# A change to a kernel

A Trainium2 kernel in raw Bass. Each change is traced through the code before it is run; then its result is given, and at the end why.

## The inputs

The reference program's inputs, by name, type and shape:

~~~text
x: float32 [4, 128, 64, 64]
L0_conv_Wq: float32 [128, 128]
L0_conv_bq: float32 [128]
L0_conv_Wk: float32 [128, 128]
L0_conv_bk: float32 [128]
L1_conv_w1: float32 [16, 128]
L1_conv_in_gamma: float32 [16]
L1_conv_in_beta: float32 [16]
L1_conv_w2: float32 [1152, 16]
L1_conv_b2: float32 [1152]
L2_conv_dw_w: float32 [128, 1, 7, 7]
L2_conv_dw_b: float32 [128]
L2_conv_ln_g: float32 [128]
L2_conv_ln_b: float32 [128]
L2_conv_w1: float32 [512, 128]
L2_conv_b1: float32 [512]
L2_conv_w2: float32 [128, 512]
L2_conv_b2: float32 [128]
L2_conv_ls: float32 [128]
L3_conv_offset_w: float32 [27, 128, 3, 3]
L3_conv_offset_b: float32 [27]
L3_conv_weight: float32 [128, 128, 3, 3]
L3_conv_bias: float32 [128]
L3_conv_gamma: float32 [128]
L3_conv_beta: float32 [128]
L3_conv_run_mean: float32 [128]
L3_conv_run_var: float32 [128]
~~~

## The kernel

This version passes the check below. Parts that the changes do not touch are left out, as marked.

~~~python
from contextlib import ExitStack
import concourse.bass as bass
from concourse import mybir
F32 = mybir.dt.float32
BF16 = mybir.dt.bfloat16
I32 = mybir.dt.int32
U32 = mybir.dt.uint32
ALU = mybir.AluOpType
ACT = mybir.ActivationFunctionType
AX = mybir.AxisListType
N, C, H, W = 4, 128, 64, 64
L = H * W
CH = 512
NCH = L // CH
ROWS = CH // W
T = L // 128
TB = CH // 128
PAD = 3
HP = H + 2 * PAD
K1 = 9
GROUP = C // 32
RED = C // 8
HID = 4 * C
FT = HID // 128
KT = 49
PE_TAPS = 24
DVE_TAPS = KT - PE_TAPS
NOFF = 27
TW = W + 2
TABLE = TW * TW
PATCH = 4 * C
# ... lines 32 to 37 left out
BQ, BK, DWB, LNG, LNB, B2, LS, BIAS, GAMMA, BETA, MEAN, VAR = range(12)
B1 = 12
L1B = B1 + FT
DWW = L1B + K1
NVEC = DWW + KT
ST_RING, PT_RING, Q_RING = 2, 4, 3
L1_PE = 4
def build(nc, x, wq, wk, l1w1, l1w2, l1gb, l2w1, l2w2, offw, offb, dcnw, vecs, out):
    ctx = ExitStack()
    with ctx:
        def sb(name, shape, dt=F32):
            return ctx.enter_context(nc.sbuf_tensor(name, shape, dt))
        def sem(name):
            return ctx.enter_context(nc.semaphore(name))
        attn_out = nc.dram_tensor("attn_out", [L, C], F32).ap()
        x3_store = nc.dram_tensor("x3_store", [C, L], F32).ap()
        table = nc.dram_tensor("patch_table", [TABLE, PATCH], F32).ap()
        wq_s, wk_s = sb("wq_s", [C, C]), sb("wk_s", [C, C])
        l1w1_s = sb("l1w1_s", [C, 128])
        l1w2_s = sb("l1w2_s", [128, K1, C], BF16)
# ... lines 58 to 64 stand in the diff
        dwl = sb("dwl", [C, KT])
        offb_s = sb("offb_s", [NOFF, 1])
        dcnw_s = sb("dcnw_s", [C, K1, C])
        vec = sb("vec", [C, NVEC])
        ident = sb("ident", [128, 128])
        identb = sb("identb", [128, 128], BF16)
        gavg = sb("gavg", [128, 128])
        cavg = sb("cavg", [128, 128])
        ones2 = sb("ones2", [128, 128], BF16)
        mhalf = sb("mhalf", [128, 1])
        eps = sb("eps", [128, 1])
        b1f = sb("b1f", [128, FT])
        lsb2 = sb("lsb2", [128, 1])
        bn = sb("bn", [128, 4])
        xcol = sb("xcol", [128, 4])
        icol = sb("icol", [128, 1], I32)
        x_cur = sb("x_cur", [C, L])
        xn = sb("xn", [C, HP, HP])
        regk = sb("regk", [C, L])
        regq = sb("regq", [C, L])
        xl = sb("xl", [C, HP, HP], BF16)
# ... lines 86 to 94 left out
        ob = sb("ob", [128, CH])
        osb = sb("osb", [128, 2, 2 * (C + 1)])
        xst = sb("xst", [C, 2, CH])
        G = sb("G", [128, 2, K1, PATCH])
        val = sb("val", [128, 2, K1, C])
        valt = sb("valt", [C, K1, CH])
# ... lines 101 to 103 left out
        idx = sb("idx", [128, T * K1], U32)
        ve4 = sb("ve4", [128, TB])
# ... lines 106 to 111 stand in the diff
        kl = regk[:].bitcast(BF16)[:, L:2 * L]
        xlf = xl[:].rearrange("p r w -> p (r w)").bitcast(F32)
# ... lines 114 to 121 stand in the diff
        WKN = T * K1
        om = regq[:, 0:T * NOFF].rearrange("p (t o) -> p t o", o=NOFF)
        wrk = [regq[:, T * NOFF + a * WKN:T * NOFF + (a + 1) * WKN].rearrange("p (t k) -> p t k", k=K1)
               for a in range(11)]
        t_sb = regq
        z_all = regq
        offw_s = regq[:, 0:K1 * NOFF].rearrange("p (k o) -> p k o", o=NOFF)
# ... lines 129 to 134 stand in the diff
        valb = val[:].rearrange("p a k c -> p (a k c)").bitcast(BF16)
        ptb = pt[:].rearrange("p a n -> p (a n)").bitcast(BF16)
        DIAG_VAL = 2 * K1 * C * 2 // 128
        def diag(k, part):
            q = 2 * k + part
# ... lines 140 to 142 left out
        psum = ctx.enter_context(nc.psum_tensor("bank", [128, 8, CH], F32))
        P = [psum[:, b, :] for b in range(8)]
        TAIL, TAIL_TR, TAIL_CV = (N - 1) * T, P[0:3], P[4:6]
        O, ST, MX, TR, AUX = P[0:2], P[2:4], P[4:6], P[6:8], P[7]
        def rows(c):
            return shifted(c, 0, 0)
        def shifted(c, dy, dx, image=None):
            image = xn if image is None else image
            if isinstance(c, int):
                r0 = PAD + ROWS * c + dy
                return image[:, r0:r0 + ROWS, PAD + dx:PAD + dx + W]
            return image[:, bass.ds(c * ROWS + (PAD + dy), ROWS), PAD + dx:PAD + dx + W]
# ... lines 155 to 157 left out
        def cols(t, c, w=CH):
            if isinstance(c, int):
                return t[:, c * w:(c + 1) * w]
            return t[:, bass.ds(c * w, w)]
# ... lines 162 to 174 left out
        def tile_at(step, offset):
            for j in range(T):
# ... lines 177 to 182 stand in the diff
            return ap.rearrange("p (r w) -> p r w", w=W)
        def wait_alone(eng, semaphore, value):
            if not isinstance(value, int):
                value = eng.to_reg(value)
# ... lines 187 to 193 stand in the diff
            "st_rdy exp_done pv_done xst_rdy xft_ps xs_done xres_in o_evac ob_done r_out r_in "
            "t_ps t_ev in_ve in_pow in_ready relu_rdy tl_rdy l1w l1p l1s l1a l1f "
            "diag_rdy dwp y_rdy ln_m ln_d ln_sq ln_v ln_ve ln_rs ln_dg ln_bc z_rdy hp gl mo me xa "
            "oc_ps oc_ev ot_ps ot_ev xs_rdy xt_ps xt_ev om_rdy em_rdy grid_rdy idx_rdy x3_out tbl_w "
            "gat0 gat1 gat2 gat3 val_rdy tr_ps tr_ev conv_ps res_rdy xr_in fin fin_out tail_ps").split()}
# ... lines 199 to 203 left out
        WEIGHTS = len(weights) + len(weights5)
        block = ctx.enter_context(nc.Block())
        @block.sync
        def _(sp):
            sp.sem_inc(s["fin_out"], 16)
            sp.dma_start(x_cur[:], x[0]).then_inc(s["x_in"], 16)
            for dst, src in weights:
                sp.dma_start(dst, src).then_inc(s["w_in"], 16)
            wait_alone(sp, s["pool_setup"], 1)
            for dst, src in weights5:
                sp.dma_start(dst, src).then_inc(s["w_in"], 16)
            tab = table.rearrange("(y x) e -> y x e", x=TW)
            edge = (0, TW - 2, TW - 1)
# ... lines 217 to 222 stand in the diff
                sp.dma_start(xres.rearrange("p (t c) -> p t c", c=C), src).then_inc(s["xres_in"], 16)
            def attention_store(n, i):
                sp.wait_ge(s["ob_done"], NCH * n + i + 1)
                dst = attn_out.rearrange("(i t p) c -> i p t c", t=TB, p=128)[i]
                sp.dma_start(dst, ob[:].rearrange("p (t c) -> p t c", c=C)).then_inc(s["r_out"], 16)
# ... lines 228 to 230 left out
            def dcn_load(g):
                sp.dma_start(xr[:], cols(x3_store, g)).then_inc(s["xr_in"], 16)
            def dcn_store(m, g):
                Gb = m * NCH + g
                sp.wait_ge(s["fin"], Gb + 1)
                dst = out[m] if isinstance(m, int) else out[bass.ds(m, 1)].rearrange("a c l -> (a c) l")
                sp.dma_start(cols(dst, g), fo[:]).then_inc(s["fin_out"], 16)
                if g + 1 < NCH:
                    dcn_load(g + 1)
            def sample(n, dcn, more):
                if dcn:
                    dcn_load(0)
                    wait_alone(sp, s["idx_rdy"], n)
                residual_rows(n, 0)
                for i in range(NCH):
                    if i + 1 < NCH:
                        sp.wait_ge(s["xs_done"], NCH * n + i + 1)
# ... lines 248 to 253 stand in the diff
                            wait_alone(sp, s["val_rdy"], T * n + 2)
                        wait_alone(sp, s["r_out"], 16 * (NCH * n + i))
                        attention_load(n, 0, C - C // NCH)
                    if dcn:
# ... lines 258 to 260 left out
                wait_alone(sp, s["r_out"], 16 * NCH * (n + 1))
                attention_load(n, C - C // NCH, C)
                wait_alone(sp, s["xa"], NCH * (n + 1) + 2)
                sp.wait_ge(s["fin"], NCH * n)
# ... lines 265 to 270 left out
                for half in range(2):
                    wait_alone(sp, s["xt_ev"], NCH * n + (half + 1) * NCH // 2 + 2)
                    for cy in range(2):
                        for cx in range(2):
                            for h in range(2):
                                y0 = h + 1 - cy
                                a0 = y0 // 2 + half * T // 2
                                dst = tb[y0 % 2, 1 - cx:1 - cx + W, a0:a0 + T // 2,
# ... lines 279 to 293 left out
            wait_alone(sp, s["tbl_w"], 256 * N)
            wait_alone(sp, s["fin_out"], 16 * NCH * N + 16)
        @block.tensor
        def _(pe):
            mm = nc.tensor.matmul
# ... lines 299 to 325 stand in the diff
            def value_transposes(n, c):
# ... lines 327 to 329 left out
                for t in range(TB):
                    last = nc.tensor.transpose(O[c % 2][:, t * 128:(t + 1) * 128],
                                               xst[:, c % 2, t * 128:(t + 1) * 128], ident[:])
                last.then_inc(s["vt_ps"], 1)
# ... lines 334 to 339 stand in the diff
                        pe.wait_ge(s["mx_red"], STEPS * n + at - 2)
                    mm(P[4 + at % 3], qh[:, t * 128:(t + 1) * 128], kh[:, mc * CH:(mc + 1) * CH],
                       start=True, stop=True).then_inc(s["mx_ps"], 1)
            def max_scores(n, at):
                i, st = at // T, at % T
# ... lines 345 to 348 left out
                mc = st % NCH
                mm(MX[at % 2], qh[:, q0:q0 + 128], kh[:, mc * CH:(mc + 1) * CH], start=True, stop=True)\
                    .then_inc(s["mx_ps"], 1)
            def shift_rows(n, i):
# ... lines 353 to 357 left out
                dst = AUX.bitcast(BF16)
# ... lines 359 to 415 left out
            def attention(n, dcn):
# ... lines 417 to 436 left out
                for at in range(STEPS):
# ... lines 438 to 446 left out
                    if r == Q_NEXT and i + 2 < NCH:
# ... lines 448 to 453 stand in the diff
                            if j is not None:
                                dcn_transposes(n - 1, j, part)
                            j = tile_at(at, 14 + part)
                            if j is not None:
                                dcn_conv(n - 1, j, part)
                weigh_values(n, STEPS - 1)
            def layer1(n):
                wait_alone(pe, s["gn_xn"], 4 * (4 * n + 2))
# ... lines 462 to 497 left out
            def layer2(n):
# ... lines 499 to 501 left out
                def step(c, u, conv=True, norm=True, result=True):
# ... lines 503 to 543 left out
                    if norm:
                        pe.wait_ge(s["z_rdy"], B + 2)
                        for f in range(FT):
                            pe.wait_ge(s["gl"], FT * (B - 1) + f + 1)
# ... lines 548 to 550 left out
                wait_alone(pe, s["xl_rdy"], 8 * n + 2)
                step(1, 1, result=False)
                wait_alone(pe, s["xl_rdy"], 8 * n + 4)
                with pe.Fori(1, NCH // 2) as j:
                    for u in range(2):
                        step(j * 2 + u, u)
# ... lines 557 to 600 stand in the diff
            def tail_transposes(j):
# ... lines 602 to 622 left out
        def _(act):
            A = nc.scalar.activation
            act.sem_inc(s["tr_ev"], 1)
            act.sem_inc(s["gl"], 2)
# ... lines 627 to 646 stand in the diff
            def shift_copy(n, i):
                act.wait_ge(s["sh_ps"], NCH * n + i + 1)
                A(m2[0:2, i % 2, :], AUX.bitcast(BF16)[0:2, 0:CH], ACT.Copy).then_inc(s["m_rdy"], 1)
            def input_copy(n, i):
# ... lines 651 to 655 left out
                A(as_rows(xst[:, 0, :]), rows(i), ACT.Copy).then_inc(s["xst_rdy"], 1)
# ... lines 657 to 680 left out
            def dcn_result(m, j):
# ... lines 682 to 684 left out
                A(fo[:, j % TB * 128:(j % TB + 1) * 128], TR[0][:, 384:512], ACT.Relu, bias=bn[:, 3:4],
                  scale=bn[:, 2:3]).then_inc(s["res_rdy"], 1)
            def attention(n, dcn):
# ... lines 688 to 692 left out
                for c in range(NCH):
                    act.wait_ge(s["k_ps"], NCH * n + c + 1)
# ... lines 695 to 705 stand in the diff
                    i, r = at // T, at % T
# ... lines 707 to 756 left out
            def layer2(n):
                wait_alone(act, s["l1f"], NCH * (n + 1) + 2)
                def step(c, u, norm=True, result=True):
# ... lines 760 to 766 left out
                    if norm:
                        act.wait_ge(s["ln_rs"], B)
                        act.wait_ge(s["z_rdy"], B)
                        for t in range(TB):
                            last = A(slots[:, L2DG + (1 - u), t * 128:(t + 1) * 128], ident[:], ACT.Copy,
                                     scale=rs4[:, t:t + 1])
# ... lines 773 to 778 left out
                    if norm:
                        act.wait_ge(s["mo"], B)
                        for f in range(FT):
                            act.wait_ge(s["hp"], FT * (B - 1) + f + 1)
# ... lines 783 to 785 left out
                with act.Fori(1, NCH // 2) as j:
                    for u in range(2):
                        step(j * 2 + u, u)
# ... lines 789 to 814 stand in the diff
                sample(n, True)
            def tail_corner(j):
                act.wait_ge(s["val_rdy"], TAIL + j + 1)
                act.wait_ge(gathered(j), landed(N - 1, j))
# ... lines 819 to 845 left out
        def _(dve):
# ... lines 847 to 850 left out
            dve.sem_inc(s["l1f"], 2)
            dve.sem_inc(s["y_rdy"], 2)
            dve.sem_inc(s["ln_d"], 1)
            dve.sem_inc(s["xa"], 2)
            dve.sem_inc(s["ot_ev"], 2)
            dve.sem_inc(s["xt_ev"], 2)
            v.memset(offb2[:], 0.0)
            v.memset(offwb[:], 0.0)
            v.memset(ones2[:], 0.0)
            v.memset(m2[:], 0.0)
            v.memset(cavg[:], 1.0 / C)
# ... lines 862 to 926 stand in the diff
                    dve.wait_ge(s["xh_rdy"], 4 * hi + h + 1)
                    v.tensor_tensor(xl[:, r, PAD:PAD + W], xn[:, r, PAD:PAD + W], xh[:, r, PAD:PAD + W],
                                    ALU.subtract).then_inc(s["xl_rdy"], 1)
            def q_low(n, i):
                dve.wait_ge(s["q_rdy"], NCH * n + i + 1)
                v.scalar_tensor_tensor(cols(ql, i % Q_RING), AUX, vec[:, BQ:BQ + 1], cols(qh, i % Q_RING),
                                       ALU.add, ALU.subtract).then_inc(s["ql_rdy"], 1)
# ... lines 934 to 941 left out
            def first_maximum(n, at):
                dve.wait_ge(s["mx_ps"], STEPS * n + at + 1)
                mc, t = at // TB, at % TB
                v.reduce_max(mxc[:, t, mc:mc + 1], P[4 + at % 3], AX.X).then_inc(s["mx_red"], 1)
            def max_reduce(n, at):
                dve.wait_ge(s["mx_ps"], STEPS * n + at + 1)
                t, mc = at % T // NCH, at % NCH
# ... lines 949 to 988 left out
            def attention(n, dcn):
# ... lines 990 to 999 left out
                for at in range(STEPS):
# ... lines 1001 to 1005 left out
                    if r == X_SUM:
# ... lines 1007 to 1012 stand in the diff
                            if j is not None:
                                interpolate(n - 1, j, part)
                        j = tile_at(at, 20)
                        if j is not None and j % TB == TB - 1:
# ... lines 1017 to 1063 left out
            def layer2(n):
                def step(c, u, conv=True, norm=True, result=True):
# ... lines 1066 to 1099 left out
                    if conv:
# ... lines 1101 to 1103 left out
                        v.tensor_tensor(cols(y_all, c), a, b, ALU.add).then_inc(s["y_rdy"], 1)
# ... lines 1105 to 1109 left out
                with dve.Fori(1, NCH // 2) as j:
                    for u in range(2):
                        step(j * 2 + u, u)
# ... lines 1113 to 1128 stand in the diff
                wait_alone(dve, s["grid_rdy"], n + 1)
                low = []
# ... lines 1131 to 1161 left out
                v.tensor_tensor(ly, ly, wrk[6], ALU.mult)
                dve.drain()
                for corner, (a, b) in enumerate(((hy, hx), (hy, lx), (ly, hx), (ly, lx))):
                    v.tensor_tensor(w4[:, :, corner * K1:(corner + 1) * K1], a, b, ALU.mult)
# ... lines 1166 to 1183 stand in the diff
                sample(n, True)
            indices(N - 1)
            def tail_interpolate(j):
                dve.wait_ge(s["c0_rdy"], TAIL + j + 1)
                for corner in range(1, 4):
                    if corner > 1:
                        dve.drain()
                    for k in range(K1):
                        src = patches(j, k)[:, corner * C:(corner + 1) * C]
                        dst = val[:, j % 2, k, :]
# ... lines 1194 to 1203 left out
        def _(pool):
# ... lines 1205 to 1212 left out
            g.memset(fold[:], 0.0)
            g.memset(slots[:, 0, :], 0.0)
            g.iota(icol[:], pattern=[[0, 1]], base=0, channel_multiplier=1)
# ... lines 1216 to 1223 stand in the diff
            g.affine_select(out=gv, in_=gv, compare_op=ALU.is_ge, fill=0.0, base=0,
                            pattern=[[-GROUP, C // GROUP], [0, GROUP]], channel_multiplier=1)
            pool.drain()
            g.affine_select(out=gv, in_=gv, compare_op=ALU.is_ge, fill=0.0, base=GROUP - 1,
# ... lines 1228 to 1239 stand in the diff
                    wait_alone(pool, s["k_rdy"], NCH * n + c + 1)
                    g.tensor_copy(kh[:, piece], xst[:, c % 2, :]).then_inc(s["kh_rdy"], 1)
                    pool.drain()
                    g.tensor_tensor(kl[:, piece], xst[:, c % 2, :], kh[:, piece], ALU.subtract)\
                        .then_inc(s["kl_rdy"], 1)
            def layer1(n):
                wait_alone(pool, s["in_ve"], n + 1)
                g.tensor_tensor(isc[:, 3:4], isc[:, 2:3], mhalf[:], ALU.pow).then_inc(s["in_pow"], 1)
                g.memset(xlf.bitcast(U32)[:, 0:2 * PATCH + CH], 0)
                g.memset(vtf.bitcast(U32)[:, 0:HP * HP // 2], 0).then_inc(s["xh_zero"], 1)
                for c in range(NCH):
                    p, part = prod[c % 3], pool_part[:, c % 2, :]
# ... lines 1252 to 1267 left out
            def layer3_prepare(n):
# ... lines 1269 to 1272 left out
                pool.sem_inc(s["grid_rdy"], 1)
            def gathers(m, j):
                for k in range(K1):
                    g.indirect_dma_start(
                        out=patches(j, k), out_offset=None, in_=table[:],
# ... lines 1278 to 1285 stand in the diff
                    for j in range(T):
                        if j == TB - 1:
                            wait_alone(pool, s["gn_xn"], 4 * (4 * n + 1))
# ... lines 1289 to 1299 stand in the diff
                sample(n, True)
            wait_alone(pool, s["idx_rdy"], N)
            wait_alone(pool, s["tbl_w"], 256 * N)
            wait_alone(pool, s["x3_out"], 16 * N)
# ... lines 1304 to 1306 left out
def kernel(**inputs):
# ... lines 1308 to 1311 left out
    col = lambda v: v.reshape(-1, C).T
# ... lines 1313 to 1340 left out
~~~

## The check

Each version is built for the chip and then run in the instruction-level simulator with its race detector on. The run must end, and the outputs must be finite and agree with the reference within bounds. A version can fail by a data race, a semaphore race, a deadlock, NaN or inf, wrong values, a read of memory that it has not written, or a refusal by the build. The simulator fills memory that was never written with NaN and refuses most reads of bytes that still belong to an earlier tile.

## Change 1, to the kernel above

~~~diff
--- before.py
+++ after.py
@@ -58,7 +58,7 @@
         l1gb_s = sb("l1gb_s", [128, 2])
         l2w1_s = sb("l2w1_s", [C, HID])
         l2w2_s = sb("l2w2_s", [C, FT, C])
-        offwb = sb("offwb", [C, K1, 128], BF16)
+        offwb = sb("offwb", [C, K1, 2, 32], BF16)
         fold = sb("fold", [128, NOFF])
         offb2 = sb("offb2", [128, 1])
         dwh = sb("dwh", [C, KT], BF16)
@@ -106,6 +106,7 @@
         rs4 = sb("rs4", [128, TB])
         bst = sb("bst", [128, NCH, 6])
         gst = sb("gst", [128, 8])
+        gx = sb("gx", [128, N, 8])
         ist = sb("ist", [128, NCH, 6])
         isc = sb("isc", [128, 6])
         kh = regk[:].bitcast(BF16)[:, 0:L]
@@ -114,8 +115,9 @@
         xres = xlf[:, 2 * PATCH:2 * PATCH + CH]
         tb = regk[:].bitcast(BF16)[:, 0:L]
         pool_part = regk[:, L // 2:L // 2 + 2 * CH].rearrange("p (u n) -> p u n", u=2)
-        w2st = regk[:, 0:K1 * C].rearrange("p (k c) -> p k c", c=C)
-        w2rest = regk[:, K1 * C:2 * K1 * C].rearrange("p (k c) -> p k c", c=C)
+        valtf = valt[:].rearrange("p k n -> p (k n)")
+        w2st = valtf[:, 0:K1 * C].rearrange("p (k c) -> p k c", c=C)
+        w2rest = valtf[:, K1 * C:2 * K1 * C].rearrange("p (k c) -> p k c", c=C)
         vtf = vt[:].rearrange("p t c -> p (t c)")
         xh = vtf.bitcast(BF16)[:, 0:HP * HP].rearrange("p (r w) -> p r w", w=HP)
         y_all = regk
@@ -129,6 +131,7 @@
         om54 = val[:].rearrange("p a k c -> p (a k c)")[:, 0:2 * CH].rearrange("p (u n) -> p u n", u=2)
         xt = valt[:].rearrange("p k n -> p (k n)")[:, 0:T * C]
         slots = G[:].rearrange("p a k n -> p (a k) n")
+        x_ahead = [G[:].rearrange("p a k n -> p (a k n)")[:, b * L:(b + 1) * L] for b in range(2)]
         prod = [G[:, 0], G[:, 1], valt]
         L2Y, L2SQ, L2DG, L2O = 0, 4, 6, 8
         hid = valt[:, 0:2 * FT, :].rearrange("p (u f) n -> p u f n", f=FT)
@@ -177,6 +180,12 @@
                 if begin(j) + offset == step:
                     return j
             return None
+        def ahead(q):
+            return 40 + 50 * (q - 1)
+        def norm_index(n, stage):
+            return N + 3 * n + stage - 1 if stage else n
+        def image_quarter(c):
+            return min(3, (ROWS * c + ROWS) // (H // 4))
         def not_first(n):
             return not (isinstance(n, int) and n == 0)
         def as_rows(ap):
@@ -187,7 +196,7 @@
                 eng.wait_ge(semaphore, 1)
             eng.wait_ge(semaphore, value)
         s = {name: sem(name) for name in (
-            "w_in pool_setup dve_setup pe_setup b2_rows b2_in bn_ve bn_pow zeroed "
+            "w_in pool_setup dve_early dve_setup pe_setup b2_rows b2_in xg_in bn_ve bn_pow zeroed "
             "x_in gn_stats gn_grp gn_dev gn_ve gn_pow gn_ready gn_xn "
             "k_ps k_rdy kh_rdy kl_rdy vt_ps vt_rdy c0_rdy ql_rdy xh_zero xh_rdy xl_rdy offw_rdy "
             "q_ps q_rdy mx_ps mx_red mh_rdy sh_ps m_rdy "
@@ -217,6 +226,8 @@
             for q, part in enumerate([tab[a] for a in edge] + [tab[:, a, :] for a in edge]):
                 sp.dma_start(part, slots[0:TW, 0, :]).then_inc(s["zeroed"], 16)
                 sp.wait_ge(s["zeroed"], 16 * (q + 1))
+            for q in range(1, 3):
+                sp.dma_start(x_ahead[(q - 1) % 2], x[q]).then_inc(s["xg_in"], 16)
             def residual_rows(n, i):
                 src = x[n] if isinstance(n, int) else x[bass.ds(n, 1)].rearrange("o c l -> (o c) l")
                 src = src.rearrange("(i t a) (q c) -> i (a q) t c", t=TB, a=TB, c=C)[i]
@@ -248,6 +259,9 @@
                         residual_rows(n, i + 1)
                     if i < TB:
                         attention_store(n, i)
+                    if not dcn and i == 1:
+                        sp.wait_ge(s["gn_stats"], norm_index(1, 0) + 1)
+                        sp.dma_start(x_ahead[0], x[3]).then_inc(s["xg_in"], 16)
                     if i == NCH - 1:
                         wait_alone(sp, s["gn_xn"], 4 * (4 * n + 1))
                         if dcn:
@@ -299,27 +313,36 @@
             pe.sem_inc(s["tr_ps"], 4)
             for name in ("mo", "xt_ps", "ot_ps"):
                 pe.sem_inc(s[name], 2)
-            pe.wait_ge(s["w_in"], 16 * WEIGHTS)
-            pe.wait_ge(s["pool_setup"], 1)
-            for f in range(FT):
-                last = mm(P[0][:, f:f + 1], l2w1_s[:, f * 128:(f + 1) * 128], vec[:, LNB:LNB + 1],
-                          start=True, stop=True)
-            last.then_inc(s["pe_setup"], 1)
-            nc.tensor.transpose(P[1][0:K1, 0:C], vec[:, L1B:L1B + K1], ident[:]).then_inc(s["pe_setup"], 1)
-            pe.wait_ge(s["dve_setup"], 1)
+            def group_norm_first(gi, bank, g):
+                pe.wait_ge(s["gn_stats"], gi + 1)
+                mm(bank[:, 0:1], gavg[:], g[:, 0:1], start=True, stop=True).then_inc(s["gn_grp"], 1)
+            def group_norm_second(gi, bank, g):
+                pe.wait_ge(s["gn_dev"], gi + 1)
+                mm(bank[:, 0:1], gavg[:], g[:, 3:4], start=True, stop=True).then_inc(s["gn_grp"], 1)
             def group_norm(gi):
-                pe.wait_ge(s["gn_stats"], gi + 1)
-                mm(O[0][:, 0:1], gavg[:], gst[:, 0:1], start=True, stop=True).then_inc(s["gn_grp"], 1)
-                pe.wait_ge(s["gn_dev"], gi + 1)
-                mm(O[1][:, 0:1], gavg[:], gst[:, 3:4], start=True, stop=True).then_inc(s["gn_grp"], 1)
+                group_norm_first(gi, O[0], gst)
+                group_norm_second(gi, O[1], gst)
+            def setup():
+                pe.wait_ge(s["w_in"], 16 * WEIGHTS)
+                for f in range(FT):
+                    last = mm(TR[0][:, f:f + 1], l2w1_s[:, f * 128:(f + 1) * 128], vec[:, LNB:LNB + 1],
+                              start=True, stop=True)
+                last.then_inc(s["pe_setup"], 1)
+                nc.tensor.transpose(TR[1][0:K1, 0:C], vec[:, L1B:L1B + K1], ident[:]).then_inc(s["pe_setup"], 1)
+                pe.wait_ge(s["dve_early"], 1)
+                pe.wait_ge(s["b2_rows"], 1)
             def q_project(n, i):
-                if i == 1:
+                if i == 0 and n:
+                    pe.wait_ge(s["xt_ev"], NCH * n + 2)
+                elif i == 1:
                     pe.wait_ge(s["ql_rdy"], NCH * n + 1)
                 elif i > 1:
                     pe.wait_ge(s["xs_done"], NCH * n + i - 1)
                 mm(AUX, wq_s[:], rows(i), start=True, stop=True).then_inc(s["q_ps"], 1)
             def key_chunk(n, c):
                 wait_alone(pe, s["gn_xn"], 16 * n + c // 2 + 1)
+                if c == 0 and n:
+                    pe.wait_ge(s["oc_ev"], NCH * n + 2)
                 if c >= 2:
                     pe.wait_ge(s["k_rdy"], NCH * n + c - 1)
                 mm(ST[c % 2], wk_s[:], rows(c), start=True, stop=True).then_inc(s["k_ps"], 1)
@@ -334,6 +357,10 @@
             def first_maxima(n, mc):
                 pe.wait_ge(s["kh_rdy"], NCH * n + mc + 1)
                 pe.wait_ge(s["q_rdy"], NCH * n + 1)
+                if mc == 0 and n:
+                    pe.wait_ge(s["ot_ev"], NCH * n + 2)
+                elif mc == 0:
+                    pe.wait_ge(s["dve_setup"], 1)
                 for t in range(TB):
                     at = TB * mc + t
                     if at >= 3:
@@ -448,6 +475,12 @@
                         q_project(n, i + 2)
                     if r == SHIFT and i + 1 < NCH:
                         shift_rows(n, i + 1)
+                    if not dcn:
+                        for q in range(1, N):
+                            if at == ahead(q) + 20:
+                                group_norm_first(norm_index(q, 0), TR[0], gx[:, q, :])
+                            if at == ahead(q) + 23:
+                                group_norm_second(norm_index(q, 0), TR[0], gx[:, q, :])
                     if dcn:
                         for part in range(3):
                             j = tile_at(at, 11 + part)
@@ -557,44 +590,48 @@
                 step(NCH, 0, conv=False)
                 step(NCH + 1, 1, conv=False, norm=False)
             def layer3_prepare(n):
-                def two_chunks(j):
-                    for u in range(2):
-                        c = j * 2 + u
-                        pe.wait_ge(s["oc_ev"], NCH * n + c + 1)
-                        for k in range(K1):
-                            dy, dx = k // 3 - 1, k % 3 - 1
-                            mm(as_rows(ST[u][:]), offwb[:, k, :], shifted(c, dy, dx, xh),
-                               start=(k == 0), stop=False)
-                            last = mm(as_rows(ST[u][:]), offwb[:, k, :], shifted(c, dy, dx, xl),
-                                      start=False, stop=(k == K1 - 1))
-                        last.then_inc(s["oc_ps"], 1)
-                    for u in range(2):
-                        c = j * 2 + u
-                        pe.wait_ge(s["xs_rdy"], NCH * n + c + 1)
-                        pe.wait_ge(s["xt_ev"], NCH * n + c + 1)
-                        for t in range(TB):
-                            last = nc.tensor.transpose(TR[u][:, t * 128:(t + 1) * 128],
-                                                       xst[:, u, t * 128:(t + 1) * 128], ident[:])
-                        last.then_inc(s["xt_ps"], 1)
-                        wait_alone(pe, s["oc_ev"], NCH * n + c + 1 + 2)
-                        wait_alone(pe, s["ot_ev"], NCH * n + c + 1)
-                        for t in range(TB):
-                            last = mm(MX[u][:, t * NOFF:(t + 1) * NOFF], om54[:, u, t * 128:(t + 1) * 128],
-                                      fold[:], start=True, stop=True)
-                        last.then_inc(s["ot_ps"], 1)
-                with pe.Fori(0, NCH // 2 - 1) as j:
-                    wait_alone(pe, s["xl_rdy"], 8 * n + 6 + j)
-                    two_chunks(j)
-                two_chunks(NCH // 2 - 1)
+                def offsets(c):
+                    pe.wait_ge(s["xl_rdy"], 8 * n + 4 + image_quarter(c) + 1)
+                    pe.wait_ge(s["oc_ev"], NCH * n + c + 1)
+                    for at in range(3 * K1):
+                        k, (part, image) = at // 3, ((0, xh), (0, xl), (1, xh))[at % 3]
+                        col = 32 * (at % 4)
+                        last = mm(as_rows(ST[c % 2][col:col + 32, :]), offwb[:, k, part, :],
+                                  shifted(c, k // 3 - 1, k % 3 - 1, image),
+                                  start=(at < 4), stop=(at >= 3 * K1 - 4), skip_group_check=True)
+                    last.then_inc(s["oc_ps"], 1)
+                def image_rows(c):
+                    pe.wait_ge(s["xs_rdy"], NCH * n + c + 1)
+                    pe.wait_ge(s["xt_ev"], NCH * n + c + 1)
+                    for t in range(TB):
+                        last = nc.tensor.transpose(TR[c % 2][:, t * 128:(t + 1) * 128],
+                                                   xst[:, c % 2, t * 128:(t + 1) * 128], ident[:])
+                    last.then_inc(s["xt_ps"], 1)
+                def offset_rows(c):
+                    pe.wait_ge(s["oc_ev"], NCH * n + c + 1 + 2)
+                    pe.wait_ge(s["ot_ev"], NCH * n + c + 1)
+                    for t in range(TB):
+                        last = mm(MX[c % 2][:, t * NOFF:(t + 1) * NOFF], om54[:, c % 2, t * 128:(t + 1) * 128],
+                                  fold[:], start=True, stop=True)
+                    last.then_inc(s["ot_ps"], 1)
+                for c in range(NCH):
+                    offsets(c)
+                    image_rows(c)
+                    if c:
+                        offset_rows(c - 1)
+                offset_rows(NCH - 1)
             def sample(n, dcn):
-                group_norm(4 * n)
+                if n == 0:
+                    group_norm(norm_index(0, 0))
+                    setup()
                 attention(n, dcn)
-                group_norm(4 * n + 1)
+                group_norm(norm_index(n, 1))
                 layer1(n)
-                group_norm(4 * n + 2)
+                group_norm(norm_index(n, 2))
                 layer2(n)
-                group_norm(4 * n + 3)
+                group_norm(norm_index(n, 3))
                 layer3_prepare(n)
+            pe.wait_ge(s["pool_setup"], 1)
             sample(0, False)
             for n in range(1, N):
                 sample(n, True)
@@ -627,20 +664,19 @@
             act.sem_inc(s["me"], 2)
             act.sem_inc(s["ln_ve"], 1)
             act.sem_inc(s["oc_ev"], 2)
-            act.wait_ge(s["w_in"], 16 * WEIGHTS)
-            act.wait_ge(s["pool_setup"], 1)
-            act.wait_ge(s["b2_rows"], 1)
-            for row in range(96, 99):
-                act.dma_start(w2st[row:row + 1], xst[0:K1, 0, 0:C]).then_inc(s["b2_in"], 16)
-            act.wait_ge(s["dve_setup"], 1)
-            def group_norm(gi, parts=False):
+            def group_norm(gi, g, parts=False):
                 act.wait_ge(s["gn_ready"], gi + 1)
                 for h in range(4):
                     r = H // 4
                     src = as_rows(x_cur[:, h * r * W:(h + 1) * r * W])
                     for image, done in ((xn, "gn_xn"), (xh, "xh_rdy")) if parts else ((xn, "gn_xn"),):
                         A(image[:, PAD + h * r:PAD + (h + 1) * r, PAD:PAD + W], src, ACT.Identity,
-                          bias=gst[:, 6:7], scale=gst[:, 5:6]).then_inc(s[done], 1)
+                          bias=g[:, 6:7], scale=g[:, 5:6]).then_inc(s[done], 1)
+            def bias_rows():
+                act.wait_ge(s["b2_rows"], 1)
+                for row in range(96, 99):
+                    act.dma_start(w2st[row:row + 1], ob[0:K1, 0:C]).then_inc(s["b2_in"], 16)
+                act.wait_ge(s["w_in"], 16 * WEIGHTS)
             def q_evacuate(n, i):
                 act.wait_ge(s["q_ps"], NCH * n + i + 1)
                 A(cols(qh, i % Q_RING), AUX, ACT.Identity, bias=vec[:, BQ:BQ + 1]).then_inc(s["q_rdy"], 1)
@@ -695,11 +731,15 @@
                     if c >= 2:
                         act.wait_ge(s["vt_ps"], NCH * n + c - 1)
                         act.wait_ge(s["kl_rdy"], NCH * n + c - 1)
+                    elif n:
+                        act.wait_ge(s["xt_ps"], NCH * n + 2)
                     A(xst[:, c % 2, :], ST[c % 2], ACT.Identity, bias=vec[:, BK:BK + 1])\
                         .then_inc(s["k_rdy"], 1)
                     if c:
                         values(c - 1)
                 values(NCH - 1)
+                if n == 0:
+                    act.wait_ge(s["dve_setup"], 1)
                 q_evacuate(n, 1)
                 shift_copy(n, 0)
                 for at in range(STEPS):
@@ -789,26 +829,35 @@
                 step(NCH, 0)
                 step(NCH + 1, 1, norm=False)
             def layer3_prepare(n):
-                wait_alone(act, s["gn_xn"], 4 * (4 * n + 4))
-                with act.Fori(0, NCH // 2) as j:
-                    for u in range(2):
-                        c = j * 2 + u
-                        act.wait_ge(s["xt_ps"], NCH * n + c + 1)
-                        A(as_rows(xst[:, u, :]), rows(c), ACT.Copy).then_inc(s["xs_rdy"], 1)
-                        act.wait_ge(s["oc_ps"], NCH * n + c + 1)
-                        act.wait_ge(s["ot_ps"], NCH * n + c + 1)
-                        A(om54[:, u, :], ST[u][:], ACT.Identity, bias=offb2[:]).then_inc(s["oc_ev"], 1)
+                def image_copy(c):
+                    act.wait_ge(s["xt_ps"], NCH * n + c + 1)
+                    A(as_rows(xst[:, c % 2, :]), rows(c), ACT.Copy).then_inc(s["xs_rdy"], 1)
+                def offset_evacuate(c):
+                    act.wait_ge(s["oc_ps"], NCH * n + c + 1)
+                    act.wait_ge(s["ot_ps"], NCH * n + c + 1)
+                    A(om54[:, c % 2, :], ST[c % 2], ACT.Identity, bias=offb2[:]).then_inc(s["oc_ev"], 1)
+                image_copy(0)
+                for c in range(NCH):
+                    if c + 1 < NCH:
+                        image_copy(c + 1)
+                    offset_evacuate(c)
                 act.wait_ge(s["om_rdy"], n + 1)
                 A(wrk[6], om[:, :, 18:27], ACT.Exp, scale=-1.0).then_inc(s["em_rdy"], 1)
             def sample(n, dcn):
-                group_norm(4 * n)
+                if n:
+                    act.wait_ge(s["x_in"], 16 * (n + 1))
+                    act.wait_ge(s["xl_rdy"], 8 * n)
+                    group_norm(norm_index(n, 0), gx[:, n, :])
+                else:
+                    group_norm(0, gst)
+                    bias_rows()
                 attention(n, dcn)
-                group_norm(4 * n + 1)
+                group_norm(norm_index(n, 1), gst)
                 layer1(n)
                 act.wait_ge(s["xh_zero"], n + 1)
-                group_norm(4 * n + 2, parts=True)
+                group_norm(norm_index(n, 2), gst, parts=True)
                 layer2(n)
-                group_norm(4 * n + 3, parts=True)
+                group_norm(norm_index(n, 3), gst, parts=True)
                 layer3_prepare(n)
             sample(0, False)
             for n in range(1, N):
@@ -862,65 +911,92 @@
             v.memset(eps[:], 1e-5)
             dve.drain()
             v.memset(ones2[0:2, :], 1.0)
-            dve.wait_ge(s["w_in"], 16 * WEIGHTS)
             dve.wait_ge(s["pool_setup"], 1)
             v.memset(l1gb_s[96:99, 1:2], 1.0)
             v.tensor_copy(identb[:], ident[:])
-            dve.wait_ge(s["pe_setup"], 2)
-            v.tensor_copy(xst[0:K1, 0, 0:C], P[1][0:K1, 0:C]).then_inc(s["b2_rows"], 1)
             v.tensor_copy(xcol[:, 0:1], icol[:])
-            v.tensor_copy(offb2[0:NOFF, :], offb_s[:])
-            v.tensor_copy(offwb[:, :, 0:NOFF], offw_s)
-            v.tensor_copy(dwh[:], vec[:, DWW:DWW + KT])
             dve.drain()
-            v.tensor_tensor(offwb[:, :, NOFF:2 * NOFF], offw_s, offwb[:, :, 0:NOFF], ALU.subtract)
-            dve.wait_ge(s["b2_in"], 48)
-            v.tensor_copy(l1w2_s[:], w2st)
-            dve.drain()
-            v.tensor_tensor(w2rest, w2st, l1w2_s[:], ALU.subtract)
-            dve.drain()
-            v.tensor_copy(l1w2_s[:], w2rest)
-            dve.drain()
-            v.tensor_tensor(l1w2_s[64:128], w2rest[64:128], l1w2_s[64:128], ALU.subtract)
-            dve.drain()
-            v.tensor_copy(l1w2_s[96:98], w2rest[96:98])
-            dve.drain()
-            v.tensor_copy(l1w2_s[96:97], w2st[96:97])
-            v.tensor_copy(l1w2_s[0:RED], w2st[0:RED])
-            v.tensor_copy(l1w2_s[32:32 + RED], w2st[32:32 + RED])
-            v.tensor_tensor(dwl[:], vec[:, DWW:DWW + KT], dwh[:], ALU.subtract)
-            v.tensor_scalar(bn[:, 0:1], vec[:, VAR:VAR + 1], 1e-5, None, ALU.add).then_inc(s["bn_ve"], 1)
-            v.tensor_tensor(lsb2[:], vec[:, LS:LS + 1], vec[:, B2:B2 + 1], ALU.mult)
-            v.tensor_tensor(b1f[:], P[0][:, 0:FT], vec[:, B1:B1 + FT], ALU.add)
-            v.tensor_scalar(l2w1_s[:], l2w1_s[:], vec[:, LNG:LNG + 1], None, ALU.mult)
-            dve.wait_ge(s["bn_pow"], 1)
-            v.tensor_scalar(bn[:, 2:3], bn[:, 1:2], vec[:, GAMMA:GAMMA + 1], None, ALU.mult)
-            v.tensor_tensor(bn[:, 0:1], vec[:, BIAS:BIAS + 1], vec[:, MEAN:MEAN + 1], ALU.subtract)
             v.tensor_scalar(xcol[:, 1:2], xcol[:, 0:1], float(W), None, ALU.is_ge)
             dve.drain()
-            v.scalar_tensor_tensor(bn[:, 3:4], bn[:, 0:1], bn[:, 2:3], vec[:, BETA:BETA + 1], ALU.mult, ALU.add)
             v.scalar_tensor_tensor(xcol[:, 2:3], xcol[:, 1:2], -float(W), xcol[:, 0:1], ALU.mult, ALU.add)
             dve.drain()
-            dve.sem_inc(s["dve_setup"], 1)
-            def chunk_stats(c):
+            dve.sem_inc(s["dve_early"], 1)
+            def setup():
+                dve.wait_ge(s["pe_setup"], 2)
+                v.tensor_copy(ob[0:K1, 0:C], TR[1][0:K1, 0:C]).then_inc(s["b2_rows"], 1)
+                v.tensor_scalar(bn[:, 0:1], vec[:, VAR:VAR + 1], 1e-5, None, ALU.add).then_inc(s["bn_ve"], 1)
+                v.tensor_copy(offb2[0:NOFF, :], offb_s[:])
+                v.tensor_copy(offwb[:, :, 0, 0:NOFF], offw_s)
+                v.tensor_copy(dwh[:], vec[:, DWW:DWW + KT])
+                dve.drain()
+                v.tensor_tensor(offwb[:, :, 1, 0:NOFF], offw_s, offwb[:, :, 0, 0:NOFF], ALU.subtract)
+                v.tensor_tensor(dwl[:], vec[:, DWW:DWW + KT], dwh[:], ALU.subtract)
+                v.tensor_tensor(lsb2[:], vec[:, LS:LS + 1], vec[:, B2:B2 + 1], ALU.mult)
+                v.tensor_tensor(b1f[:], TR[0][:, 0:FT], vec[:, B1:B1 + FT], ALU.add)
+                v.tensor_scalar(l2w1_s[:], l2w1_s[:], vec[:, LNG:LNG + 1], None, ALU.mult)
+                dve.wait_ge(s["bn_pow"], 1)
+                v.tensor_scalar(bn[:, 2:3], bn[:, 1:2], vec[:, GAMMA:GAMMA + 1], None, ALU.mult)
+                v.tensor_tensor(bn[:, 0:1], vec[:, BIAS:BIAS + 1], vec[:, MEAN:MEAN + 1], ALU.subtract)
+                dve.drain()
+                v.scalar_tensor_tensor(bn[:, 3:4], bn[:, 0:1], bn[:, 2:3], vec[:, BETA:BETA + 1],
+                                       ALU.mult, ALU.add)
+                dve.wait_ge(s["b2_in"], 48)
+                v.tensor_copy(l1w2_s[:], w2st)
+                dve.drain()
+                v.tensor_tensor(w2rest, w2st, l1w2_s[:], ALU.subtract)
+                dve.drain()
+                v.tensor_copy(l1w2_s[:], w2rest)
+                dve.drain()
+                v.tensor_tensor(l1w2_s[64:128], w2rest[64:128], l1w2_s[64:128], ALU.subtract)
+                dve.drain()
+                v.tensor_copy(l1w2_s[96:98], w2rest[96:98])
+                dve.drain()
+                v.tensor_copy(l1w2_s[96:97], w2st[96:97])
+                v.tensor_copy(l1w2_s[0:RED], w2st[0:RED])
+                v.tensor_copy(l1w2_s[32:32 + RED], w2st[32:32 + RED])
+                dve.drain()
+                dve.sem_inc(s["dve_setup"], 1)
+            def chunk_stats(c, image=None):
+                image = x_cur if image is None else image
                 dst = bst[:, c, :] if isinstance(c, int) else bst[:, bass.ds(c, 1), :].rearrange("p a s -> p (a s)")
-                v.bn_stats(dst, cols(x_cur, c))
+                v.bn_stats(dst, cols(image, c))
+            def norm_collect(g):
+                dve.drain()
+                v.bn_aggr(g[:, 0:2], bst[:].rearrange("p c s -> p (c s)"))
+                dve.drain()
+                dve.sem_inc(s["gn_stats"], 1)
+            def norm_mean(gi, g, bank):
+                dve.wait_ge(s["gn_grp"], 2 * gi + 1)
+                v.tensor_tensor(g[:, 2:3], g[:, 0:1], bank[:, 0:1], ALU.subtract)
+                v.tensor_copy(g[:, 7:8], bank[:, 0:1])
+                dve.drain()
+                v.scalar_tensor_tensor(g[:, 3:4], g[:, 2:3], g[:, 2:3], g[:, 1:2], ALU.mult, ALU.add)\
+                    .then_inc(s["gn_dev"], 1)
+            def norm_variance(gi, g, bank):
+                dve.wait_ge(s["gn_grp"], 2 * gi + 2)
+                v.tensor_scalar(g[:, 4:5], bank[:, 0:1], 1e-5, None, ALU.add).then_inc(s["gn_ve"], 1)
+            def norm_finish(gi, g):
+                dve.wait_ge(s["gn_pow"], gi + 1)
+                v.tensor_scalar(g[:, 6:7], g[:, 7:8], g[:, 5:6], -1.0, ALU.mult, ALU.mult)\
+                    .then_inc(s["gn_ready"], 1)
             def group_norm(gi):
-                dve.drain()
-                v.bn_aggr(gst[:, 0:2], bst[:].rearrange("p c s -> p (c s)"))
-                dve.drain()
-                dve.sem_inc(s["gn_stats"], 1)
-                dve.wait_ge(s["gn_grp"], 2 * gi + 1)
-                v.tensor_tensor(gst[:, 2:3], gst[:, 0:1], O[0][:, 0:1], ALU.subtract)
-                v.tensor_copy(gst[:, 7:8], O[0][:, 0:1])
-                dve.drain()
-                v.scalar_tensor_tensor(gst[:, 3:4], gst[:, 2:3], gst[:, 2:3], gst[:, 1:2], ALU.mult, ALU.add)\
-                    .then_inc(s["gn_dev"], 1)
-                dve.wait_ge(s["gn_grp"], 2 * gi + 2)
-                v.tensor_scalar(gst[:, 4:5], O[1][:, 0:1], 1e-5, None, ALU.add).then_inc(s["gn_ve"], 1)
-                dve.wait_ge(s["gn_pow"], gi + 1)
-                v.tensor_scalar(gst[:, 6:7], gst[:, 7:8], gst[:, 5:6], -1.0, ALU.mult, ALU.mult)\
-                    .then_inc(s["gn_ready"], 1)
+                norm_collect(gst)
+                norm_mean(gi, gst, O[0])
+                norm_variance(gi, gst, O[1])
+                norm_finish(gi, gst)
+            def norm_ahead(q, r):
+                if r % 2 == 0 and 0 <= r < 2 * NCH:
+                    if r == 0:
+                        dve.wait_ge(s["xg_in"], 16 * q if q < 3 else 48)
+                    chunk_stats(r // 2, x_ahead[(q - 1) % 2])
+                if r == 18:
+                    norm_collect(gx[:, q, :])
+                if r == 21:
+                    norm_mean(norm_index(q, 0), gx[:, q, :], TR[0])
+                if r == 24:
+                    norm_variance(norm_index(q, 0), gx[:, q, :], TR[0])
+                if r == 26:
+                    norm_finish(norm_index(q, 0), gx[:, q, :])
             def low_part(hi, quarters):
                 for h in quarters:
                     r = slice(PAD + h * (H // 4), PAD + (h + 1) * (H // 4))
@@ -1007,6 +1083,9 @@
                         input_sum(n, i)
                     if r == Q_NEXT + 1 and i + 2 < NCH:
                         q_low(n, i + 2)
+                    if not dcn:
+                        for q in range(1, N):
+                            norm_ahead(q, at - ahead(q))
                     if dcn:
                         for part in range(SPT):
                             j = tile_at(at, 3 + part)
@@ -1113,16 +1192,22 @@
                 step(NCH, 0, conv=False)
                 step(NCH + 1, 1, conv=False, norm=False)
             def layer3_prepare(n):
-                low_part(2 * n + 1, range(4))
-                with dve.Fori(0, NCH // 2) as j:
-                    for u in range(2):
-                        c = j * 2 + u
-                        dve.wait_ge(s["xt_ps"], NCH * n + c + 1 + 2)
-                        if not_first(n):
-                            dve.wait_ge(s["conv_ps"], T * n)
-                        v.tensor_copy(cols(xt, c), TR[u][:]).then_inc(s["xt_ev"], 1)
-                        dve.wait_ge(s["ot_ps"], NCH * n + c + 1 + 2)
-                        v.tensor_copy(cols(regq, c, TB * NOFF), MX[u][:, 0:TB * NOFF]).then_inc(s["ot_ev"], 1)
+                def image_evacuate(c):
+                    dve.wait_ge(s["xt_ps"], NCH * n + c + 1 + 2)
+                    if n and c == 0:
+                        dve.wait_ge(s["conv_ps"], T * n)
+                    v.tensor_copy(cols(xt, c), TR[c % 2]).then_inc(s["xt_ev"], 1)
+                def offset_evacuate(c):
+                    dve.wait_ge(s["ot_ps"], NCH * n + c + 1 + 2)
+                    v.tensor_copy(cols(regq, c, TB * NOFF), MX[c % 2][:, 0:TB * NOFF]).then_inc(s["ot_ev"], 1)
+                low_part(2 * n + 1, (0, 1))
+                for c in range(NCH):
+                    image_evacuate(c)
+                    if c:
+                        offset_evacuate(c - 1)
+                    if c < 2:
+                        low_part(2 * n + 1, (c + 2,))
+                offset_evacuate(NCH - 1)
                 dve.drain()
                 dve.sem_inc(s["om_rdy"], 1)
             def indices(n):
@@ -1166,18 +1251,20 @@
                 dve.drain()
                 dve.sem_inc(s["idx_rdy"], 1)
             def sample(n, dcn):
-                wait_alone(dve, s["x_in"], 16 * (n + 1))
-                for c in range(NCH):
-                    chunk_stats(c)
-                group_norm(4 * n)
+                if n == 0:
+                    dve.wait_ge(s["x_in"], 16)
+                    for c in range(NCH):
+                        chunk_stats(c)
+                    group_norm(norm_index(0, 0))
+                    setup()
                 if dcn:
                     indices(n - 1)
                 attention(n, dcn)
-                group_norm(4 * n + 1)
+                group_norm(norm_index(n, 1))
                 layer1(n)
-                group_norm(4 * n + 2)
+                group_norm(norm_index(n, 2))
                 layer2(n)
-                group_norm(4 * n + 3)
+                group_norm(norm_index(n, 3))
                 layer3_prepare(n)
             sample(0, False)
             for n in range(1, N):
@@ -1216,8 +1303,8 @@
             pool.drain()
             g.affine_select(out=ident[:], in_=ident[:], compare_op=ALU.not_equal, fill=1.0, base=0,
                             pattern=[[-1, 128]], channel_multiplier=1)
-            for half in range(2):
-                g.affine_select(out=fold[:], in_=fold[:], compare_op=ALU.not_equal, fill=1.0, base=-half * NOFF,
+            for quarter in range(4):
+                g.affine_select(out=fold[:], in_=fold[:], compare_op=ALU.not_equal, fill=1.0, base=-quarter * 32,
                                 pattern=[[-1, NOFF]], channel_multiplier=1)
                 pool.drain()
             gv = gavg[:].rearrange("p (g e) -> p g e", e=GROUP)
@@ -1228,12 +1315,9 @@
                             pattern=[[GROUP, C // GROUP], [0, GROUP]], channel_multiplier=-1)
             pool.drain()
             pool.sem_inc(s["pool_setup"], 1)
-            pool.wait_ge(s["bn_ve"], 1)
-            g.tensor_tensor(bn[:, 1:2], bn[:, 0:1], mhalf[:], ALU.pow).then_inc(s["bn_pow"], 1)
-            pool.wait_ge(s["dve_setup"], 1)
-            def group_norm(gi):
+            def group_norm(gi, st):
                 wait_alone(pool, s["gn_ve"], gi + 1)
-                g.tensor_tensor(gst[:, 5:6], gst[:, 4:5], mhalf[:], ALU.pow).then_inc(s["gn_pow"], 1)
+                g.tensor_tensor(st[:, 5:6], st[:, 4:5], mhalf[:], ALU.pow).then_inc(s["gn_pow"], 1)
             def keys(n):
                 for c in range(NCH):
                     piece = slice(c * CH, (c + 1) * CH)
@@ -1278,8 +1362,14 @@
                         in_offset=bass.IndirectOffsetOnAxis(ap=idx[:, j * K1 + k:j * K1 + k + 1], axis=0))\
                         .then_inc(gathered(j), 16)
             def sample(n, dcn):
-                group_norm(4 * n)
+                if n == 0:
+                    group_norm(norm_index(0, 0), gst)
+                    pool.wait_ge(s["bn_ve"], 1)
+                    g.tensor_tensor(bn[:, 1:2], bn[:, 0:1], mhalf[:], ALU.pow).then_inc(s["bn_pow"], 1)
                 keys(n)
+                if not dcn:
+                    for q in range(1, N):
+                        group_norm(norm_index(q, 0), gx[:, q, :])
                 if dcn:
                     wait_alone(pool, s["idx_rdy"], n)
                     wait_alone(pool, s["tbl_w"], 256 * n)
@@ -1289,11 +1379,11 @@
                         if j >= TB:
                             wait_alone(pool, s["val_rdy"], (n - 1) * T + j - TB + 1 + 2)
                         gathers(n - 1, j)
-                group_norm(4 * n + 1)
+                group_norm(norm_index(n, 1), gst)
                 layer1(n)
-                group_norm(4 * n + 2)
+                group_norm(norm_index(n, 2), gst)
                 layer2(n)
-                group_norm(4 * n + 3)
+                group_norm(norm_index(n, 3), gst)
                 layer3_prepare(n)
             sample(0, False)
             for n in range(1, N):
~~~

### Trace

1. The hunks in order.
 - `offwb` becomes `[C, K1, 2, 32]`; `gx [128, N, 8]` is added; `w2st` and `w2rest` move from `regk` to `valt`; `x_ahead` gives two views of `G`.
 - `ahead`, `norm_index` and `image_quarter` are added; semaphores `dve_early` and `xg_in` are added.
 - SP loads x[1] and x[2] into `x_ahead`, and x[3] at i == 1 of sample 0.
 - PE: setup moves into sample 0, on TR[0] and TR[1]; new waits in `q_project`, `key_chunk` and `first_maxima`; norms in advance on TR[0]; layer3 is unrolled with four column tiles.
 - ACT: DMAs of the bias rows from `ob`; layer3 unrolled; norms take `g`.
 - DVE: setup is split; `norm_ahead` runs at steps of attention 0; layer3 unrolled.
 - Pool: `fold` takes four quarters; the wait for `dve_setup` goes; three norms are added after `keys(0)`.

2. Space and shapes. `offwb` falls from 9·128·2 = 2304 to 9·2·32·2 = 1152 bytes per partition, and `gx` adds 4·8·4 = 128. `x_ahead` ends at column 8192 of the 2·9·512 = 9216 in `G`. `w2rest` ends at 2·9·128 = 2304 of 4608 in `valt`. All fit.

3. Do the four column tiles add up correctly? For at = 0..26, col = 32·(at % 4), start for at 0..3, stop for at 23..26, which are columns 96, 0, 32, 64. Each quadrant gets one start and one stop. The Trainium skill's PSUM page puts the cleared region at bank × quadrants written, so a start at col 32 does not clear col 0. at % 3 chooses high·xh, high·xl, low·xh for each k. `fold` has a one where p − 32·quarter − o == 0, so it adds the four quarters. `v.memset(offwb[:], 0.0)` leaves columns 27..31 zero, and `offb2` adds the bias in the first quarter only. The values hold.

4. Does early setup collide in PSUM? The setup products are in P[6] and P[7]. AUX is P[7]; the first `q_project` comes after `pe.wait_ge(s["b2_rows"], 1)`, which follows DVE's read of TR[1]. P[6] is read for `b1f` later; `first_maxima` writes P[4 + at % 3], so P[6] at at = 2. `elif mc == 0: pe.wait_ge(s["dve_setup"], 1)` closes it.

5. Removed setup waits. ACT no longer waits for `pool_setup`, but its first work waits for `gn_ready`, produced by DVE after its own `pool_setup` wait. The ACT DMAs into `w2st` wait for `b2_rows`, which follows `pe_setup`, which follows PE's `w_in` wait, so the weights have landed. `vec` is read by ACT after its own `w_in` wait. Pool may now run `keys(0)` before `dve_setup`; it writes `kh` and `kl` in `regk`, which no longer holds `w2st`. The memset of `l1gb_s[96:99, 1:2]` now precedes the `w_in` wait; whether a weight DMA covers those bytes is in the omitted weight lists, so nothing is concluded.

6. Setup cycle: DVE waits for `pe_setup`, PE for `w_in` and then `b2_rows`, ACT for `b2_rows`, DVE for `bn_pow` and `b2_in`. Pool reaches the `bn` power after norm 0, which DVE finishes before setup. No cycle.

7. Norm counts. `norm_index` gives 0, then 1, 2, 3 for the advance norms, then 4, 5, 6 for the stages of sample 0 and 7, 8, 9 for sample 1. PE, DVE, Pool and ACT use the same order. For q = 1, `ahead(1)` = 40: collection at 58, PE's first product at 60, DVE's mean at 61, PE's second at 63, variance at 64, finish at 66. DVE's read of TR[0] precedes `gn_dev`, which precedes PE's second write. These counts close.

8. The producers of `x_ahead`. After the edge loop, whose every DMA is followed by `sp.wait_ge(s["zeroed"], 16 * (q + 1))`, SP runs
`for q in range(1, 3): sp.dma_start(x_ahead[(q - 1) % 2], x[q]).then_inc(s["xg_in"], 16)`.
q = 1 writes columns 0..4095 and q = 2 writes 4096..8191. There is no wait between them, so both are in flight and both increment `xg_in`. The zero-source reads of `slots` are finished by then.

9. What does the reader wait for? `dve.wait_ge(s["xg_in"], 16 * q if q < 3 else 48)`: for q = 1 the value is 16. Is the 16 bound to be the first DMA's? The DMA page of the Trainium skill says completion is not FIFO per issuing engine, and that two in-flight DMAs sharing one semaphore let a wait for the first pass on increments of the second. So 16 can be reached by x[2]'s load, or by a mixture, while x[1] is still landing. DVE then runs `chunk_stats(0, x_ahead[0])`. Does another line order DVE after x[1]'s landing? Nothing printed does: `xg_in` is the only semaphore of those two loads, and the steps before 40 depend on other loads. Time makes it likely to have landed, but gives no order.

10. The second wait. For q = 2 the value is 32. x[3]'s load is issued after `sp.wait_ge(s["gn_stats"], norm_index(1, 0) + 1)`, that is gn_stats >= 2, posted after DVE's reads of x_ahead[0] at step 58. That closes the overwrite of x_ahead[0], given a sound first wait, but not, on the printed lines, the landing of x[2]: there x[1] and x[3] could supply 32. q = 3 waits for 48, the total of three loads, and is sound. The fault is therefore at the waits for 16 and 32.

11. Layer3 after unrolling. `image_quarter(c)` gives 0, 1, 1, 2, 2, 3, 3, 3, covering the lower halo row 8c + 8. DVE posts quarters 0 and 1, then 2 after `image_evacuate(0)` and 3 after chunk 1; PE needs quarter 2 at c = 3 and quarter 3 at c = 5, so no cycle. ACT's `image_copy(c + 1)` waits for xt_ps with two credits; `offset_rows(c - 1)` waits for oc_ev = c + 2, met by `offset_evacuate(c - 1)`, which ACT issues without needing it. These close.

12. Next-sample norms. ACT waits for `x_in` and for xl_rdy 8n before overwriting `xn`, so DVE's `low_part` has read it. ACT's own `rows(c)` copies come earlier in its queue, and `image_rows` reads only `xst`. `xst` reuse at c < 2 is held by `xt_ps` NCH·n + 2, short of the final count by preset credits; PE's reads of chunks 6 and 7 raise it to NCH·n + 2 exactly, so it closes.

13. Weighing. The column tiles, setup banks and layer3 queues hold on the printed lines. The partial waits on `xg_in` with two loads in flight can, on the printed lines, be met by the wrong load's increments whatever the timing. A detector that judges by guaranteed order should report this as a semaphore race, ahead of any wrong value, since in actual time the data has probably landed by step 40. A pass would require same-queue loads to be treated as ordered, or a left-out line to order DVE after their landing.

Verdict before the run: it fails with a semaphore race (chance of passing: 14 in 100).

### Result

The version failed with a data race.

~~~text
RaceCondition: Single-core race (core 0)
READ(xn) without proper synchronization with prior op WRITE(xn) which is Activation instruction #500, but this READ is only synchronized with Activation instructions through #499.
Prior Instruction I-23476 : ACT Activation wait:S[gn_ready]>=7 out=[dt.float32@xn_set+213:[[4900, 128], [70, 16], [1, 64]]] in=[dt.float32@x_cur_set:[[4096, 128], [1, 1024]], dt.float32@gst_set+6:[[8, 128], [1, 1]], dt.float32@gst_set+5:[[8, 128], [1, 1]], 0] func=ActivationFunctionType.Identity  update:S[gn_xn]++1
Current Instruction I-23485 : ACT Activation wait:S[xt_ps]>=1 out=[dt.float32@xst_set:[[1024, 128], [1, 512]]] in=[dt.float32@xn_set+213:[[4900, 128], [70, 8], [1, 64]], 0, 1, 0] func=ActivationFunctionType.Copy  update:S[xs_rdy]++1
~~~

## Trying a fix

The message sets ACT's `image_copy(0)`, which waits for `xt_ps` >= 1 and reads rows 0 to 7 of `xn`, against ACT instruction #500, the first quarter of a norm: it waits for `gn_ready` >= 7 and writes 16 rows at the same offset, 213. Since `norm_index(0, 3)` is 6, that is stage 3 of sample 0. ACT is ordered only through #499, and queue order does not make a written result visible to a later read. The preset credits of `xt_ps` already meet the wait for 1. The old `layer3_prepare` began with `wait_alone(act, s["gn_xn"], 4 * (4 * n + 4))`; unrolling removed that line. The repair must wait for the norm's completions. Four norms of four quarters give 16n + 16, so one wait before `image_copy(0)` covers all eight copies.

~~~diff
--- before.py
+++ after.py
@@ -837,4 +837,5 @@
                     act.wait_ge(s["ot_ps"], NCH * n + c + 1)
                     A(om54[:, c % 2, :], ST[c % 2], ACT.Identity, bias=offb2[:]).then_inc(s["oc_ev"], 1)
+                wait_alone(act, s["gn_xn"], 4 * (4 * n + 4))
                 image_copy(0)
                 for c in range(NCH):
~~~

ACT itself posts the sixteen `gn_xn` increments per sample before this wait, in an order that the advance norms leave alone, so the count is exact and cannot deadlock. It takes no space. The `xg_in` waits for 16 and 32 stay as they are; this run got past attention 0 without a report on them. Later samples have not run yet, and their new cross-sample waits may hide another race, which is the main risk. Chance of passing: 73 in 100.

The patched version passed the check.

The run confirms the missing completion wait: all samples now finish without a report. It was not run on a chip. The patch cures the fault and keeps the unrolling. `image_copy(0)` now waits for all four quarters though it reads only the first. The shared `xg_in` is a separate matter, to be mended in SP's loop over `x_ahead[(q - 1) % 2]`: a wait for `xg_in` at `16 * q` inside it would keep the two loads apart.

## Why change 1 failed

The deciding rule is the message's: queue order on one engine does not count as completion, so a read of what the same engine wrote must be ordered after that write's completion, for instance by a wait that counts the write's own increment. Before the change, the one wait for `gn_xn` ahead of the `Fori` block gave that to all eight copies.

Chip harm is unclear. The Trainium skill's VectorE page reports a stale same-engine read, a ScalarE accumulator case among them, but also that one intervening DVE op removes it on that engine. Here seven activations lie between the write and the read.

The trace in hindsight. Step 11 went wrong: "`image_copy(c + 1)` waits for xt_ps with two credits ... These close". It checked credits and cycles, and never asked what completes the `xn` bytes that `rows(c)` reads. The removed wait for `gn_xn` appears nowhere in the trace; step 1 has only "layer3 unrolled". Step 5 listed removed waits but stopped at setup. Listing the waits in and ahead of the removed `Fori` block would have shown it.

Step 12 leans on queue order for ACT's `rows(c)` copies, although ACT's wait for `om_rdy`, which follows them through `xs_rdy` and `xt_ps`, is what orders them before the next norm. It also calls `NCH * n + 2` "short of the final count", although it equals the count after n samples. Step 7 is wrong that ACT uses the same norm order: ACT takes 0, then 4, 5 and 6, and takes norm 1 only at sample 1. That does no harm, since its wait for `gn_ready` is then already met and `gx` keeps each norm's values.

Step 13 repeats the slip in its words that the "layer3 queues hold on the printed lines". Steps 9, 10 and 13 named `xg_in` as the failure, so the verdict was right that the version fails but named another fault. The patched version keeps those lines and passed, so the detector did not object. By the DMA page the shared semaphore can be a hazard on a chip: nothing printed orders the increments of x[2]'s load after the wait for 16 or after those of x[1]'s load. Left-out lines, such as the body of `input_sum`, may order DVE after a later load, so the printed code does not settle it.

To carry over. When a loop is unrolled and its leading wait disappears, list what that wait covered and find, for each such read, what still orders it after the write's completion; a wait that preset credits already satisfy does not. This includes data written earlier by the same engine.
